# A change to a kernel

A Trainium2 kernel in raw Bass. Each change is traced through the code before it is run; then its result is given, and at the end why.

## The inputs

From the reference program:

~~~python
kernel_name = 'mk_flamingo_gated_d2_seqx_r4_70efb1'
~~~

The reference program's inputs, by name, type and shape:

~~~text
x: float32 [16, 256, 512]
ctx_2048: float32 [16, 256, 512]
g_xattn: float32 [2]
g_ffn: float32 [2]
L0_ffn_gate_w: float32 [2048, 512]
L0_ffn_up_w: float32 [2048, 512]
L0_ffn_down_w: float32 [512, 2048]
L1_xattn_decay: float32 []
L1_xattn_W_in: float32 [512, 512]
L1_xattn_b_in: float32 [512]
L1_xattn_W_out: float32 [512, 512]
L1_xattn_b_out: float32 [512]
L1_xattn_gamma: float32 [512]
L1_xattn_beta: float32 [512]
L1_ffn_gate_up_packed: int32 [2816, 64]
L1_ffn_gate_up_scales: float16 [4, 2816]
L1_ffn_down_packed: int32 [512, 176]
L1_ffn_down_scales: float16 [11, 512]
~~~

## The kernel

This version passes the check below. Parts that the changes do not touch are left out, as marked.

~~~python
from contextlib import ExitStack
import concourse.bass as bass
from concourse import mybir
from concourse.alu_op_type import AluOpType as ALU
F32 = mybir.dt.float32
F32R = mybir.dt.float32r
F16 = mybir.dt.float16
BF16 = mybir.dt.bfloat16
F8E5 = mybir.dt.float8e5
I32 = mybir.dt.int32
ACT = mybir.ActivationFunctionType
AX = mybir.AxisListType
P = 128
# ... lines 14 to 16 left out
WT_COLS = 3 * 512
CHUNK_TILES = 12
# ... lines 19 to 28 left out
        for lag, body in stages:
# ... lines 30 to 41 left out
def wait_item(eng, sem, n, back=0, per=1, of=None):
# ... lines 43 to 47 left out
def wait_slot(eng, sem, n, slot, slots, dmas=1):
# ... lines 49 to 51 left out
class Memory:
# ... lines 53 to 58 left out
    def sem(self, name):
        return self.ctx.enter_context(self.nc.semaphore(name))
    def sems(self, name, n):
        return [self.sem(f"{name}{i}") for i in range(n)]
def split_matmul(pe, out, stationary, moving, first, last):
    for n, (a, b) in enumerate(HIHI_HILO_LOHI):
        mm = pe.matmul(out, stationary[a], moving[b], start=first and n == 0, stop=last and n == 2)
    return mm
def ticks(n_ticks, stages):
    for t in range(n_ticks):
        for lag, count, body in stages:
            if 0 <= t - lag < count:
                body(t - lag)
def weight_place(W, i):
    c, kind, j = i // CHUNK_TILES, i % CHUNK_TILES // 4, i % 4
    at = kind * 512 + j * P
    return [w[:, c % 2, :, at:at + P] for w in W]
def attend(nc, io, shared, W):
    B, S, D = io["x"].shape
    ST, DB = S // P, D // P
    NX, NL, RING = 5, 4, 6
    NW = 2 * CHUNK_TILES
    NS = 512 // BLOCK
    with ExitStack() as ctx:
        m = Memory(nc, ctx)
        X = m.sbuf("x_tiles", [P, NX, ST, D])
        C = m.sbuf("ctx_tiles", [P, 2, ST, D])
        CT = m.sbuf("ctx_transposed", [P, DB, S])
        Q = m.sbuf("q", [P, ST, D])
        Qp = [m.sbuf(f"q_{s}", [P, ST, D], F32R) for s in ("hi", "lo")]
        Kp = [m.sbuf(f"k_{s}", [P, 2, ST, D], F32R) for s in ("hi", "lo")]
        Vp = [m.sbuf(f"vT_{s}", [P, 2, DB, S], F32R) for s in ("hi", "lo")]
        Ep = [m.sbuf(f"exp_{s}", [P, RING, D], F32R) for s in ("hi", "lo")]
        L = m.sbuf("w_tiles", [P, NL, 512])
# ... lines 93 to 106 left out
        WoutT = C[:].rearrange("p a t d -> p (a t) d")
        bin_, bout = m.sbuf("b_in_columns", [P, DB]), m.sbuf("b_out_row", [1, D])
        bw, sumw = m.sbuf("b_in_weighted", [P, DB]), m.sbuf("state_weight_sum", [P, 1])
        cw_rows, summ = Q[0:2 * B, 0], Q[0:B, 1]
# ... lines 111 to 117 left out
        x_loaded, x_stored = m.sems("x_loaded", 3), m.sems("x_stored", 2)
        c_loaded, ct_loaded = m.sems("c_loaded", 2), m.sem("ct_loaded")
        w_loaded = m.sems("w_loaded", NL)
# ... lines 121 to 126 left out
        q_ready, qhi_ready, qlo_ready = m.sem("q_ready"), m.sem("qhi_ready"), m.sem("qlo_ready")
        khi_ready, klo_ready = m.sem("khi_ready"), m.sem("klo_ready")
        vhi_ready, vlo_ready = m.sem("vhi_ready"), m.sem("vlo_ready")
# ... lines 130 to 134 left out
        w_turned, w_hi, w_lo = m.sem("w_turned"), m.sem("w_hi"), m.sem("w_lo")
# ... lines 136 to 142 left out
        x_out = shared["x1"].rearrange("(b t p) d -> b p t d", p=P, t=ST)
        w_in = io["w_tiles"].rearrange("(i p) d -> i p d", p=P)
        gates, ident = shared["gates"], shared["ident"]
# ... lines 146 to 157 left out
        def _(sp):
            def load_x(n):
                if n >= NX:
                    sp.wait_ge(x_stored[(n - NX) % 2], loaded_at(n - NX, 2))
# ... lines 162 to 172 stand in the diff
                    sp.wait_ge(w_turned, i - NL + 1)
                sp.dma_start(L[:, i % NL], w_in[i]).then_inc(w_loaded[i % NL], 16)
            def const(dst, src, loaded=consts_loaded):
                sp.dma_start(dst, src).then_inc(loaded, 16)
# ... lines 177 to 183 left out
            load_w(0)
            load_w(1)
            load_ct(0)
            load_c(1)
            const(gates[:, 0:2], io["g_xattn"].rearrange("(a n) -> a n", a=1).to_broadcast([P, 2]))
            const(gates[:, 2:4], io["g_ffn"].rearrange("(a n) -> a n", a=1).to_broadcast([P, 2]))
            load_w(2)
            load_x(2)
            load_w(3)
            next_w = NL
            for t in range(T_ALL):
                while next_w < min(NW, w_first(t + 2)):
                    load_w(next_w)
                    next_w += 1
                if 3 <= t + 2 < B:
                    load_x(t + 2)
                if 1 <= t - 1 < B:
                    load_ct(t - 1)
# ... lines 202 to 208 stand in the diff
                if t == B // 2:
                    const(WinT[:], io["W_inT"].rearrange("(e p) n -> p e n", p=P), projections_loaded)
                    const(bin_[:], io["b_in"], projections_loaded)
# ... lines 212 to 214 left out
            sp.dma_start(shared["summary"], summ).then_inc(summary_stored, 16)
# ... lines 216 to 219 left out
        def _(pool):
            pool.memset(ident[:], 0.0).then_inc(const_order, 1)
            pool.memset(shared["minus_half"][:], -0.5).then_inc(const_order, 1)
# ... lines 223 to 227 left out
            def rstd_of(n):
# ... lines 229 to 234 left out
                own_wait(pool, shared["passed_pool"])
                pool.tensor_scalar(veps[:], mv[:, h, :, 1], LN_EPS, float(D), ALU.add, ALU.mult).then_inc(rstd_order, 1)
                pool.tensor_scalar(minus_mean[:], mv[:, h, :, 0], -1.0, None, ALU.mult).then_inc(rstd_order, 1)
                pool.wait_ge(rstd_order, n * 3 + 2)
                pool.tensor_tensor(rstd[:, h], veps[:], shared["minus_half"][:, 0:ST], ALU.pow).then_inc(rstd_order, 1)
                pool.wait_ge(rstd_order, n * 3 + 3)
                pool.tensor_tensor(shift[:, h], minus_mean[:], rstd[:, h], ALU.mult).then_inc(shift_ready, 1)
# ... lines 242 to 255 stand in the diff
                pool.tensor_tensor(w, w, A[:, i % 2], ALU.subtract).then_inc(w_sub, 1)
                pool.wait_ge(w_sub, i + 1)
                wb = w.rearrange("p (k i) -> p k i", i=BLOCK)
                pool.tensor_tensor(wb, wb, w_scale[:, i % NL].unsqueeze(2).to_broadcast([P, NS, BLOCK]),
                                   ALU.mult).then_inc(w_back, 1)
            rstd_of(0)
            for t in range(T_ALL):
# ... lines 263 to 268 left out
                if at_tick(t - 1, 1) is not None:
# ... lines 270 to 272 left out
                if at_tick(t, 0) is not None:
                    w_values(at_tick(t, 0))
        @block.scalar
        def _(act):
            act.wait_ge(consts_loaded, 16 * CONSTS)
            act.activation(gates[:], gates[:], ACT.Tanh).then_inc(gates_ready, 1)
            act.activation(keep[0:1, 1:2], keep[0:1, 0:1], ACT.Sigmoid).then_inc(keep_ready, 1)
            def k_hi(n):
# ... lines 281 to 283 left out
                    act.wait_ge(cw_added, n - 1)
                act.activation(Kp[0][:, h], C[:, h], ACT.Copy).then_inc(khi_ready, 1)
            def norm(n, t):
# ... lines 287 to 293 stand in the diff
                act.wait_ge(q_ready, (n + 1) * ST)
                if n:
                    act.wait_ge(scores_ready, n * DB)
                act.activation(Qp[0][:], Q[:], ACT.Copy).then_inc(qhi_ready, 1)
# ... lines 298 to 302 left out
            def e_hi(n, e):
                h, at = n % 2, n * DB + e
                act.wait_ge(rz_ready, n * 2 + e // 2 + 1)
                if at >= RING:
                    before, k = divmod(at - RING, DB)
# ... lines 308 to 311 left out
                act.activation(Ep[0][:, at % RING], pS[e][:], ACT.Copy, scale=rz[:, h, e:e + 1]).then_inc(ehi_ready, 1)
            def v_hi(n):
# ... lines 314 to 317 left out
                act.activation(Vp[0][:, h], CT[:], ACT.Copy).then_inc(vhi_ready, 1)
            def w_absolute(i):
# ... lines 320 to 322 left out
                act.activation(A[:, i % 2], L[:, i % NL], ACT.Abs, scale=ROUNDER_GAIN).then_inc(w_abs, 1)
            def w_high(i):
                act.wait_ge(w_turned, i + 1)
                act.activation(weight_place(W, i)[0], pT[:].rearrange("p (k i) -> p k i", i=P), ACT.Copy).then_inc(w_hi, 1)
            for t in range(T_ALL):
# ... lines 328 to 345 left out
                if at_tick(t, 0) is not None:
# ... lines 347 to 356 left out
        def _(dve):
# ... lines 358 to 363 left out
            def norm_aggregate(n):
                if n >= 2:
                    dve.wait_ge(shift_ready, n - 1)
                for k in range(ST):
                    dve.wait_ge(stats_ready, n * ST + k + 1)
                    own_wait(dve, shared["passed_dve"])
# ... lines 370 to 373 left out
            def inverse_sums(n, pair):
                h = n % 2
                dve.wait_ge(exps_ready, n * DB + pair * 2 + 2)
                own_wait(dve, shared["passed_dve"])
                dve.reciprocal(rz[:, h, pair * 2:pair * 2 + 2], zsum[:, h, pair * 2:pair * 2 + 2]).then_inc(rz_ready, 1)
            def e_lo(n, e):
                h, at = n % 2, n * DB + e
                dve.wait_ge(ehi_ready, at + 1)
                dve.scalar_tensor_tensor(out=Ep[1][:, at % RING], in0=pS[e][:], scalar=rz[:, h, e:e + 1],
                                         in1=Ep[0][:, at % RING].bitcast(F32), op0=ALU.mult,
                                         op1=ALU.subtract).then_inc(elo_ready, 1)
# ... lines 385 to 389 left out
            def w_values(i):
# ... lines 391 to 399 left out
                dve.tensor_tensor(w, w, rinv.unsqueeze(2).to_broadcast([P, NS, BLOCK]), ALU.mult).then_inc(w_order, 1)
            def w_round(i):
# ... lines 402 to 404 left out
                dve.tensor_tensor(L[:, i % NL], L[:, i % NL], A[:, i % 2], ALU.add).then_inc(w_front, 1)
            def w_low(i):
                hi, lo = weight_place(W, i)
                dve.wait_ge(w_hi, i + 1)
                dve.tensor_tensor(lo, pT[:].rearrange("p (k i) -> p k i", i=P), hi.bitcast(F32), ALU.subtract).then_inc(w_lo, 1)
# ... lines 410 to 414 left out
            dve.tensor_tensor_scan(row[:, ::-1], keep[0:1, 1:2].to_broadcast([1, S]), ones[0:1, 0:1].to_broadcast([1, S]),
                                   0.0, ALU.mult, ALU.add).then_inc(row_ready, 1)
            dve.wait_ge(weights_psum, 1)
            dve.tensor_scalar(wcol[:], pT[:, 0:ST], 1.0 / S, None, ALU.mult).then_inc(weights_ready, 1)
# ... lines 419 to 423 left out
            for k in range(ST):
                dve.tensor_tensor(wsel[:, k, 2 * B + 1:2 * B + 2], wcol[:, k:k + 1],
                                  wsel[:, k, 2 * B:2 * B + 1].bitcast(F32), ALU.subtract).then_inc(wsel_ready, 1)
# ... lines 427 to 429 left out
            for t in range(T_ALL):
# ... lines 431 to 437 left out
                if at_tick(t - 2, 1) is not None:
# ... lines 439 to 447 left out
                if at_tick(t, 0) is not None:
# ... lines 449 to 452 left out
                if at_tick(t, 0) is not None:
                    w_round(at_tick(t, 0))
                if at_tick(t - 1, 0) is not None:
                    w_low(at_tick(t - 1, 0))
                if at_tick(t, 1) is not None:
# ... lines 458 to 460 left out
                if at_tick(t, 1) is not None:
                    w_round(at_tick(t, 1))
                if t == B:
# ... lines 464 to 467 left out
                    dve.tensor_scalar(bw[:], bin_[:], sumw[:, 0:1], None, ALU.mult).then_inc(states_ready, 1)
# ... lines 469 to 472 left out
                    dve.tensor_tensor(cw[:], cw[:], halves[:, :, :, 1], ALU.add).then_inc(cw_ready, 1)
                    dve.wait_ge(states_psum, 1)
                    dve.wait_ge(states_ready, 1)
                    for e in range(DB):
                        dve.tensor_scalar(states[:, e], pC[:, e * B:(e + 1) * B], bw[:, e:e + 1], None, ALU.add).then_inc(states_ready, 1)
# ... lines 478 to 480 left out
        def _(pe):
            pe.wait_ge(row_ready, 1)
            for k in range(ST):
                mm = pe.matmul(pT[:, k:k + 1], row[0:1, k * P:(k + 1) * P], ones[0:1, 0:1], start=True, stop=True)
            mm.then_inc(weights_psum, 1)
            pe.wait_ge(weights_ready, 1)
            for k in range(ST):
                mm = pe.matmul(pT[:, 8:9], ones[:], wcol[:, k:k + 1], start=k == 0, stop=k == ST - 1)
# ... lines 489 to 496 stand in the diff
                    for k in range(ST):
                        mm = split_matmul(pe, pS[e][:], [x[:, h, k, e * P:(e + 1) * P] for x in Kp],
                                          [x[:, k] for x in Qp], k == 0, k == ST - 1)
                    mm.then_inc(scores_ready, 1)
            def weigh_ctx(n):
                h, at = n % 2, 2 * B - 2 * n
                if n == 0:
                    pe.wait_ge(wsel_ready, 1 + 2 * ST)
                for k in range(ST):
                    for part in (0, 1):
                        mm = pe.matmul(pC[0:2 * B, :], wsel[:, k, at:at + 2 * B], Kp[part][:, h, k],
                                       start=n == 0 and k == 0 and part == 0, stop=n == B - 1 and k == ST - 1 and part == 1)
# ... lines 509 to 515 stand in the diff
                    for k in range(ST):
                        if e == 0 and n:
                            pe.wait_ge(out_added, (n - 1) * ST + k + 1)
                        mm = split_matmul(pe, pO[k][:], [v[:, h, e, k * P:(k + 1) * P] for v in Vp],
                                          [x[:, at % RING] for x in Ep], e == 0, e == DB - 1)
                        if e == DB - 1:
                            mm.then_inc(out_ready, 1)
                    if e < DB - 1:
                        mm.then_inc(e_used, 1)
            def turn_w(i):
# ... lines 526 to 529 left out
                else:
                    pe.wait_ge(w_lo, i)
                for k in range(DB):
                    mm = pe.transpose(pT[:, k * P:(k + 1) * P], L[:, i % NL, k * P:(k + 1) * P], ident[:])
                mm.then_inc(w_turned, 1)
            for t in range(T_ALL):
# ... lines 536 to 539 left out
                if at_tick(t - 1, 0) is not None:
# ... lines 541 to 543 left out
                if at_tick(t - 1, 1) is not None:
                    turn_w(at_tick(t - 1, 1))
                if t == B:
                    pe.wait_ge(rows_ready, 1)
                    pe.wait_ge(w_lo, NW)
                    for e in range(DB):
                        mm = pe.transpose(pT[:, e * 2 * B:(e + 1) * 2 * B], cw_rows[:, e * P:(e + 1) * P], ident[0:2 * B, 0:2 * B])
                    mm.then_inc(cw_turned, 1)
                    pe.wait_ge(projections_loaded, 16 * 4)
                    pe.wait_ge(cw_ready, 2)
                    for e in range(DB):
                        for h in range(DB):
                            mm = pe.matmul(pC[:, e * B:(e + 1) * B], WinT[:, h, e * P:(e + 1) * P], cw[:, h], start=h == 0, stop=h == DB - 1)
                    mm.then_inc(states_psum, 1)
                    pe.wait_ge(states_ready, 1 + DB)
                    for e in range(DB):
                        pe.matmul(pT[0:B, :], states[:, e], WoutT[:, e], start=e == 0, stop=False)
                    pe.matmul(pT[0:B, :], ones[0:1, 0:B], bout[:], start=False, stop=True).then_inc(summary_psum, 1)
def mx_ffn(nc, io, shared, Ws):
# ... lines 563 to 571 stand in the diff
    with ExitStack() as ctx:
        m = Memory(nc, ctx)
        XR = m.sbuf("x_residual", [P, D])
        XE = m.sbuf("x_quantised", [P, 2, D])
        V = m.sbuf("h_quantised", [P, 2, 512])
        A, A_x, A_w = (m.sbuf(f"{n}_rounders", [P, 512], BF16) for n in ("h", "x", "w2"))
        XT = [m.sbuf(f"xT_{s}", [P, 2, DB, P], F32R) for s in ("hi", "lo")]
        HT = [m.sbuf(f"hT_{s}", [P, KB, P], F32R) for s in ("hi", "lo")]
        L = m.sbuf("w_tiles2", [P, NL, 512])
        stats, mv = m.sbuf("ln_stats2", [P, 6]), m.sbuf("mean_var2", [P, 2])
        veps, minus_mean = m.sbuf("var_eps2", [P, 1]), m.sbuf("minus_mean2", [P, 1])
        rstd, shift = m.sbuf("rstd2", [P, 1]), m.sbuf("minus_mean_rstd2", [P, 1])
        h_scale, x_scale, w_scale = m.sbuf("h_scales", [P, 2, NS]), m.sbuf("x_scales", [P, 2, NS]), m.sbuf("w_scales2", [P, NL, NS])
        rinv = m.sbuf("scale_inverses", [P, 3, NS])
        pG = [m.psum(f"pGate{i}") for i in range(2)]
# ... lines 587 to 593 stand in the diff
        rstd_order, shift_ready = m.sem("rstd_order2"), m.sem("shift_ready2")
        normed = m.sem("normed")
        x_order, x_abs, x_max, x_front, x_sub, x_deq = (m.sem(f"x2_{n}") for n in ("order", "abs", "max", "front", "sub", "deq"))
        x_turned, x_hi, x_lo = m.sem("x_turned"), m.sem("x_hi"), m.sem("x_lo")
        gu_ready, silu_ready, h_ready = m.sem("gate_up_ready"), m.sem("silu_ready"), m.sem("h_ready")
        h_order, h_abs, h_max, h_front, h_sub, h_deq = (m.sem(f"h2_{n}") for n in ("order", "abs", "max", "front", "sub", "deq"))
        h_turned, h_hi, h_lo = m.sem("h_turned"), m.sem("h_hi"), m.sem("h_lo")
        w_order, w_abs, w_max, w_front, w_sub, w_deq = (m.sem(f"w2_{n}") for n in ("order", "abs", "max", "front", "sub", "deq"))
        w_turned, w_hi, w_lo = m.sem("w2_turned"), m.sem("w2_hi"), m.sem("w2_lo")
        down_done, y_added = m.sem("down_done"), m.sem("y_added")
        block = ctx.enter_context(nc.Block())
# ... lines 605 to 615 stand in the diff
            dve.wait_ge(order, n * 4 + 1)
            dve.tensor_scalar(scale, scale, 1.0 / FP8_MAX, SCALE_MIN, ALU.mult, ALU.max).then_inc(order, 1)
            dve.wait_ge(order, n * 4 + 2)
            dve.reciprocal(inverse, scale).then_inc(order, 1)
            dve.wait_ge(order, n * 4 + 3)
            dve.tensor_tensor(Vb, Vb, inverse.unsqueeze(2).to_broadcast([P, NS, BLOCK]), ALU.mult).then_inc(order, 1)
        def quantise_round(dve, absolute, largest, front, n, V_, A_):
# ... lines 623 to 625 left out
            dve.tensor_tensor(V_, V_, A_, ALU.add).then_inc(front, 1)
        def quantise_back(pool, front, sub, deq, n, V_, A_, scale):
            Vb = V_.rearrange("p (k i) -> p k i", i=BLOCK)
            pool.wait_ge(front, n + 1)
            pool.tensor_tensor(V_, V_, A_, ALU.subtract).then_inc(sub, 1)
            pool.wait_ge(sub, n + 1)
            pool.tensor_tensor(Vb, Vb, scale.unsqueeze(2).to_broadcast([P, NS, BLOCK]), ALU.mult).then_inc(deq, 1)
        @block.sync
        def _(sp):
            def load_early(v):
                if v >= 2:
# ... lines 637 to 650 stand in the diff
                for part in (0, 1):
# ... lines 652 to 661 stand in the diff
                if n >= NL:
                    sp.wait_ge(w_turned, n - NL + 1)
                sp.dma_start(L[:, n % NL], w_in[i]).then_inc(w_loaded[n % NL], 16)
            load_early(0)
            load_early(1)
            load_w(FIRST_W)
            load_w(FIRST_W + 1)
            load_residual(0)
            for u in range(first, last):
                if u % 2 and 0 <= (u + 1) // 2 < NT:
# ... lines 672 to 691 stand in the diff
                mm.then_inc(turned, 1)
            def pX_free():
                if user:
                    pe.wait_ge(*user.pop())
            def turn_x(v):
                pe.wait_ge(x_deq, v + 1)
                pX_free()
                turn(pX, XE[:, v % 2], x_turned)
                user.append((x_lo, v + 1))
            def turn_w(i):
                n = i - FIRST_W
                pe.wait_ge(w_deq, n + 1)
                pX_free()
# ... lines 705 to 726 stand in the diff
                if u:
# ... lines 728 to 742 stand in the diff
                    turn_h(u - 3)
                if 0 <= u - 4 < NU:
                    down(u - 4)
                if u % 2 and 0 <= (u + 1) // 2 < NT:
                    turn_x((u + 1) // 2)
                if 0 <= u < NU:
                    gate_up(u)
                if w_at(u, 2) is not None:
                    turn_w(w_at(u, 2))
        @block.scalar
        def _(act):
            def silu(u):
                act.wait_ge(gu_ready, u + 1)
# ... lines 756 to 758 left out
            def h_high(u):
                act.wait_ge(h_turned, u + 1)
                if u:
                    act.wait_ge(down_done, u)
                act.activation(HT[0][:], pH[:].rearrange("p (k i) -> p k i", i=P), ACT.Copy).then_inc(h_hi, 1)
# ... lines 764 to 768 left out
            def norm(v):
                act.wait_ge(shift_ready, v + 1)
                act.activation(XE[:, v % 2], XE[:, v % 2], ACT.Identity, bias=shift[:, 0:1], scale=rstd[:, 0:1]).then_inc(normed, 1)
            def x_absolute(v):
                act.wait_ge(x_order, (v + 1) * 4)
                if v:
                    act.wait_ge(x_sub, v)
                act.activation(A_x[:], XE[:, v % 2], ACT.Abs, scale=ROUNDER_GAIN).then_inc(x_abs, 1)
# ... lines 777 to 783 stand in the diff
                n = i - FIRST_W
                act.wait_ge(w_order, (n + 1) * 4)
                if n:
                    act.wait_ge(w_sub, n)
                act.activation(A_w[:], L[:, n % NL], ACT.Abs, scale=ROUNDER_GAIN).then_inc(w_abs, 1)
            def w_high(i):
                act.wait_ge(w_turned, i - FIRST_W + 1)
                act.activation(weight_place(Ws[1], i)[0], pX[:].rearrange("p (k i) -> p k i", i=P), ACT.Copy).then_inc(w_hi, 1)
            for u in range(first, last):
                if 0 <= u - 1 < NU:
                    silu(u - 1)
                if w_at(u, 3) is not None:
                    w_high(w_at(u, 3))
                if 0 <= u - 3 < NU:
                    h_high(u - 3)
                if u % 2 and 0 <= (u + 3) // 2 < NT:
                    norm((u + 3) // 2)
                if 0 <= u - 1 < NU:
                    h_absolute(u - 1)
                if u % 2 and 0 <= (u + 1) // 2 < NT:
                    x_high((u + 1) // 2)
                if u % 2 and 0 <= (u + 3) // 2 < NT:
                    x_absolute((u + 3) // 2)
                if w_at(u, 0) is not None:
                    w_absolute(w_at(u, 0))
        @block.vector
        def _(dve):
            def norm_stats(v):
                dve.wait_ge(xe_loaded[v % 2], 16 * (v // 2 + 1))
                if v:
                    dve.wait_ge(shift_ready, v)
                dve.bn_stats(stats[:], XE[:, v % 2]).then_inc(stats_ready, 1)
                dve.wait_ge(stats_ready, v + 1)
                own_wait(dve, shared["passed_dve"])
                dve.bn_aggr(mv[:], stats[:]).then_inc(mv_ready, 1)
            def x_values(v):
                dve.wait_ge(normed, v + 1)
                quantise_front(dve, x_order, v, XE[:, v % 2], x_scale[:, v % 2], rinv[:, 1])
            def x_round(v):
                quantise_round(dve, x_abs, x_max, x_front, v, XE[:, v % 2], A_x[:])
            def x_low(v):
                dve.wait_ge(x_hi, v + 1)
                dve.tensor_tensor(XT[1][:, v % 2], pX[:].rearrange("p (k i) -> p k i", i=P),
                                  XT[0][:, v % 2].bitcast(F32), ALU.subtract).then_inc(x_lo, 1)
            def hidden(u):
                V_ = V[:, u % 2]
                dve.wait_ge(silu_ready, u + 1)
                dve.tensor_tensor(V_, V_, pU[u % 2][:], ALU.mult).then_inc(h_ready, 1)
# ... lines 832 to 835 left out
            def h_low(u):
                dve.wait_ge(h_hi, u + 1)
                dve.tensor_tensor(HT[1][:], pH[:].rearrange("p (k i) -> p k i", i=P), HT[0][:].bitcast(F32),
                                  ALU.subtract).then_inc(h_lo, 1)
            def w_values(i):
                n = i - FIRST_W
                dve.wait_ge(w_loaded[n % NL], 16 * (n // NL + 1))
                quantise_front(dve, w_order, n, L[:, n % NL], w_scale[:, n % NL], rinv[:, 2])
            def w_round(i):
                n = i - FIRST_W
                quantise_round(dve, w_abs, w_max, w_front, n, L[:, n % NL], A_w[:])
            def w_low(i):
                hi, lo = weight_place(Ws[1], i)
# ... lines 849 to 858 stand in the diff
                if 0 <= u - 1 < NU:
                    hidden(u - 1)
                if 0 <= u - 3 < NU:
                    h_low(u - 3)
                if 0 <= u - 1 < NU:
                    h_round(u - 1)
                if u % 2 == 0:
                    if 0 <= (u + 2) // 2 < NT:
# ... lines 867 to 879 stand in the diff
                    w_round(w_at(u, 1))
        @block.gpsimd
        def _(pool):
            def rstd_of(v):
# ... lines 884 to 887 left out
                own_wait(pool, shared["passed_pool"])
                pool.tensor_scalar(veps[:], mv[:, 1:2], LN_EPS, None, ALU.add).then_inc(rstd_order, 1)
                pool.tensor_scalar(minus_mean[:], mv[:, 0:1], -1.0, None, ALU.mult).then_inc(rstd_order, 1)
                pool.wait_ge(rstd_order, v * 3 + 2)
                pool.tensor_tensor(rstd[:], veps[:], shared["minus_half"][:, 0:1], ALU.pow).then_inc(rstd_order, 1)
                pool.wait_ge(rstd_order, v * 3 + 3)
                pool.tensor_tensor(shift[:], minus_mean[:], rstd[:], ALU.mult).then_inc(shift_ready, 1)
            for u in range(first, last):
                if 0 <= u - 1 < NU:
                    quantise_back(pool, h_front, h_sub, h_deq, u - 1, V[:, (u - 1) % 2], A[:], h_scale[:, (u - 1) % 2])
                if u % 2 == 0:
                    v = (u + 2) // 2
                    if 0 <= v < NT:
                        quantise_back(pool, x_front, x_sub, x_deq, v, XE[:, v % 2], A_x[:], x_scale[:, v % 2])
                    if 0 <= (u + 4) // 2 < NT:
                        rstd_of((u + 4) // 2)
                if w_at(u, 1) is not None:
                    n = w_at(u, 1) - FIRST_W
                    quantise_back(pool, w_front, w_sub, w_deq, n, L[:, n % NL], A_w[:], w_scale[:, n % NL])
def fp4_ffn(nc, io, shared, Wp, out):
    B = shared["summary"].shape[0]
    T, D = shared["x2"].shape
    F = io["fp4_inner"]
    DB, FB = D // P, F // P
    GT = 512 // P
    NG = T // (GT * P)
    GB = B // NG
    U = 2
    RING = 3
    USES = FB * DB + GT
    assert USES % RING == 0
    BLOCK_COLS = 2 * DB * P + D
    CH = 512
# ... lines 921 to 924 left out
    with ExitStack() as ctx:
# ... lines 926 to 932 left out
        Z = m.sbuf("z_group", [P, GT, D])
        summ = m.sbuf("summary_bc", [P, GB, D])
        gamma, beta = m.sbuf("gamma_bc", [P, D]), m.sbuf("beta_bc", [P, D])
        XT = [m.sbuf(f"x3T_{s}", [P, U, DB, GT * P], F32R) for s in ("hi", "lo")]
# ... lines 937 to 939 left out
        HT = [m.sbuf(f"h3_{s}", [P, 2, GT * P], F32R) for s in ("hi", "lo")]
# ... lines 941 to 946 left out
        pY = [m.psum(f"p3Y{i}") for i in range(GT)]
        shift_loaded = m.sem("shift_loaded")
        words_loaded, scales_loaded = m.sems("words_loaded", 2), m.sems("scales_loaded", 2)
# ... lines 950 to 955 left out
        x_loaded, stored = m.sems("x3_loaded", U), m.sems("x3_stored", U)
# ... lines 957 to 960 left out
        x_turned, x_hi, x_lo = m.sem("x3_turned"), m.sem("x3_hi"), m.sem("x3_lo")
        gu_ready, silu_ready, h_ready = m.sem("gu3_ready"), m.sem("silu3_ready"), m.sem("h3_ready")
        h_hi, h_lo, down_done = m.sem("h3_hi"), m.sem("h3_lo"), m.sem("down3_done")
        squared, meps_ready, rrms_ready, grms_ready = (m.sem(n) for n in ("squared", "meps_r", "rrms_r", "grms_r"))
        y_added = m.sem("y3_added")
        block = ctx.enter_context(nc.Block())
        gates, minus_half = shared["gates"], shared["minus_half"]
        x_in = shared["x2"].rearrange("(g t p) d -> g p t d", p=P, t=GT)
        x_out = out.rearrange("b (t p) d -> (b t) p d", p=P).rearrange("(g t) p d -> g p t d", t=GT)
        def gate_w(part, g, b, up):
            at = b * 2 * CH + g * P if part else b * BLOCK_COLS + (up * DB + g) * P
# ... lines 972 to 978 left out
        def parity(slot, b):
# ... lines 980 to 1000 left out
        def _(sp):
# ... lines 1002 to 1051 left out
        def _(dve):
# ... lines 1053 to 1158 left out
            def add_y(n, slot):
                wait_item(dve, rrms_ready, n)
                dve.tensor_scalar(grms[:], rrms[:], gates[:, 3:4], None, ALU.mult).then_inc(grms_ready, 1)
                wait_item(dve, grms_ready, n)
                for t in range(GT):
                    dve.scalar_tensor_tensor(out=X[:, slot, t], in0=pY[t][:], scalar=grms[:, t:t + 1], in1=X[:, slot, t],
                                             op0=ALU.mult, op1=ALU.add).then_inc(y_added, 1)
# ... lines 1166 to 1183 left out
        def _(pool):
# ... lines 1185 to 1208 left out
            def w_lo(i):
# ... lines 1210 to 1228 left out
        def _(act):
# ... lines 1230 to 1258 left out
            def w_hi(i):
# ... lines 1260 to 1278 left out
        def _(pe):
            def gate(n, slot, b, groups):
# ... lines 1281 to 1285 left out
                for g in groups:
# ... lines 1287 to 1291 left out
                    for part in (0, 1):
                        mm = pe.matmul(ring(b * DB + g)[:], gate_w(0, g, b, 0), XT[part][:, slot, g],
                                       start=part == 0, stop=part == 1)
                    mm.then_inc(group_ready, 1)
            def up(n, slot, b):
# ... lines 1297 to 1303 left out
                for g in range(DB):
                    mm = split_matmul(pe, pU[:], [gate_w(s, g, b, 1) for s in (0, 1)],
                                      [x[:, slot, g] for x in XT], g == 0, g == DB - 1)
                mm.then_inc(gu_ready, 1)
            def down(n, slot, b, tiles):
# ... lines 1309 to 1311 left out
                for t in tiles:
                    if b == 0:
                        wait_item(pe, y_added, n, back=1, per=GT, of=t)
                    mm = split_matmul(pe, pY[t][:], [x[:, h, t * P:(t + 1) * P] for x in HT],
# ... lines 1316 to 1318 left out
            def turn(n, slot):
                wait_item(pe, normed, n, per=3)
                for t in range(GT):
# ... lines 1322 to 1327 left out
                    for g in range(DB):
                        mm = pe.transpose(bank[:, g * P:(g + 1) * P], Z[:, t, g * P:(g + 1) * P], shared["ident"][:])
# ... lines 1330 to 1348 left out
def fp4_layer(nc, io, shared, out):
    D, F = shared["x2"].shape[1], io["fp4_inner"]
# ... lines 1351 to 1355 left out
def build(nc, io, out, debug=None):
    B, S, D = io["x"].shape
    T = B * S
    with ExitStack() as ctx:
        m = Memory(nc, ctx)
        shared = {
            "gates": m.sbuf("tanh_gates", [P, 4]), "ident": m.sbuf("identity", [P, P]),
            "minus_half": m.sbuf("minus_half", [P, 4]),
            **{f"passed_{e}": m.sem(f"passed_{e}") for e in ("sp", "dve", "pool")},
            "x1": nc.dram_tensor("x_after_attention", [T, D], F32, kind="Internal").ap(),
            "xm": nc.dram_tensor("x_after_half_ffn", [T, D], F32, kind="Internal").ap(),
            "x2": nc.dram_tensor("x_after_mx_ffn", [T, D], F32, kind="Internal").ap(),
            "xT": [nc.dram_tensor(f"x_quantisedT_{s}", [T // P, P, D], F32, kind="Internal").ap() for s in ("hi", "lo")],
            "summary": nc.dram_tensor("summary", [B, D], F32, kind="Internal").ap(),
        }
        with ExitStack() as weights:
            w = Memory(nc, weights)
            W = [[w.sbuf(f"mx_w{pair}_{s}", [P, 2, 4, WT_COLS], F32R, side="right") for s in ("hi", "lo")] for pair in range(1)]
# ... lines 1374 to 1377 left out
def kernel(**inputs):
# ... lines 1379 to 1382 left out
    D = a["x"].shape[-1]
# ... lines 1384 to 1413 left out
~~~

## The check

Each version is built for the chip and then run in the instruction-level simulator with its race detector on. The run must end, and the outputs must be finite and agree with the reference within bounds. A version can fail by a data race, a semaphore race, a deadlock, NaN or inf, wrong values, a read of memory that it has not written, or a refusal by the build. The simulator fills memory that was never written with NaN and refuses most reads of bytes that still belong to an earlier tile. The race detector takes semaphore waits and drains, with what follows from them, as order. Queue order serves between TensorE's matmuls and transposes, except in the row-tile case below; on another engine it does not order a compute instruction's write after an earlier compute instruction's read, whatever the distance. It also counts as data races, when nothing orders them, two engines on one PSUM bank and 32-partition quadrant, reads included; two matmuls from different row tiles of one tiling mode into one bank and quadrant; and two Pool instructions in which different Q7 cores both read or both write the same 16 partitions, the cores being counted from each operand's start partition. A wait on an engine's compute instruction covers its earlier compute instructions. Most reads of SBUF or PSUM bytes last written under another tensor's name are refused, padding included.

## Change 1, to the kernel above

~~~diff
--- before.py
+++ after.py
@@ -162,11 +162,11 @@
                 sp.dma_start(X[:, n % NX], x_in[n]).then_inc(x_loaded[n % 3], 16)
             def load_c(n):
                 if n >= 2:
-                    sp.wait_ge(klo_ready, n - 1)
+                    sp.wait_ge(klo_ready, (n - 1) * ST)
                 sp.dma_start(C[:, n % 2], c_in[n]).then_inc(c_loaded[n % 2], 16)
             def load_ct(n):
                 if n >= 1:
-                    sp.wait_ge(vlo_ready, n)
+                    sp.wait_ge(vlo_ready, n * 2)
                 sp.dma_start(CT[:], ct_in[n]).then_inc(ct_loaded, 16)
             def load_w(i):
                 if i >= NL:
@@ -202,7 +202,7 @@
                 if 2 <= t + 2 < B:
                     load_c(t + 2)
                 if t == B:
-                    sp.wait_ge(klo_ready, B)
+                    sp.wait_ge(klo_ready, B * ST)
                     const(WoutT, io["W_outT"].rearrange("(e p) n -> p e n", p=P), projections_loaded)
                 if 0 <= t - 2 < B:
                     store_x(t - 2)
@@ -242,14 +242,17 @@
             def k_lo(n):
                 h = n % 2
                 pool.wait_ge(khi_ready, n + 1)
-                pool.tensor_tensor(Kp[1][:, h], C[:, h], Kp[0][:, h].bitcast(F32), ALU.subtract).then_inc(klo_ready, 1)
+                for k in range(ST):
+                    pool.tensor_tensor(Kp[1][:, h, k], C[:, h, k], Kp[0][:, h, k].bitcast(F32), ALU.subtract).then_inc(klo_ready, 1)
             def q_lo(n):
                 pool.wait_ge(qhi_ready, n + 1)
-                pool.tensor_tensor(Qp[1][:], Q[:], Qp[0][:].bitcast(F32), ALU.subtract).then_inc(qlo_ready, 1)
+                for k in range(ST):
+                    pool.tensor_tensor(Qp[1][:, k], Q[:, k], Qp[0][:, k].bitcast(F32), ALU.subtract).then_inc(qlo_ready, 1)
             def v_lo(n):
                 h = n % 2
                 pool.wait_ge(vhi_ready, n + 1)
-                pool.tensor_tensor(Vp[1][:, h], CT[:], Vp[0][:, h].bitcast(F32), ALU.subtract).then_inc(vlo_ready, 1)
+                for half in (slice(0, 2), slice(2, 4)):
+                    pool.tensor_tensor(Vp[1][:, h, half], CT[:, half], Vp[0][:, h, half].bitcast(F32), ALU.subtract).then_inc(vlo_ready, 1)
             def w_values(i):
                 w = L[:, i % NL]
                 pool.wait_ge(w_front, i + 1)
@@ -287,7 +290,7 @@
                 h = n % 2
                 act.wait_ge(shift_ready, n + 1)
                 if n:
-                    act.wait_ge(qlo_ready, n)
+                    act.wait_ge(qlo_ready, n * ST)
                 act.activation(Q[:, t], X[:, n % NX, t], ACT.Identity, bias=shift[:, h, t:t + 1],
                                scale=rstd[:, h, t:t + 1]).then_inc(q_ready, 1)
             def q_hi(n):
@@ -489,8 +492,8 @@
             mm.then_inc(weights_psum, 1)
             def scores(n):
                 h = n % 2
-                pe.wait_ge(klo_ready, n + 1)
-                pe.wait_ge(qlo_ready, n + 1)
+                pe.wait_ge(klo_ready, (n + 1) * ST)
+                pe.wait_ge(qlo_ready, (n + 1) * ST)
                 for e in range(DB):
                     if n:
                         pe.wait_ge(elo_ready, (n - 1) * DB + e + 1)
@@ -509,7 +512,7 @@
                 mm.then_inc(cw_added, 1)
             def out(n):
                 h = n % 2
-                pe.wait_ge(vlo_ready, n + 1)
+                pe.wait_ge(vlo_ready, (n + 1) * 2)
                 for e in range(DB):
                     at = n * DB + e
                     pe.wait_ge(elo_ready, at + 1)
@@ -563,9 +566,17 @@
     D = shared["x1"].shape[1]
     T = shared["x1"].shape[0]
     NT, DB, KB = T // P, D // P, 512 // P
-    NV = 2 * NT
-    NU = 2 * NV
-    HALF = NU // 2
+    EARLY = NT // 2
+    visits = [(t, (0, 1)) for t in range(NT)]
+    visits += [(t, (2,)) for t in range(EARLY)] + [(t, (2, 3)) for t in range(EARLY, NT)] + [(t, (3,)) for t in range(EARLY)]
+    NV = len(visits)
+    units = [(v, c) for v, (_, chunks) in enumerate(visits) for c in chunks]
+    NU = len(units)
+    first_unit = [units.index((v, chunks[0])) for v, (_, chunks) in enumerate(visits)]
+    last_unit = [units.index((v, chunks[-1])) for v, (_, chunks) in enumerate(visits)]
+    visit_ending = {u: v for v, u in enumerate(last_unit)}
+    source_visit = [max((w for w in range(v) if visits[w][0] == t), default=None) for v, (t, _) in enumerate(visits)]
+    final_visit = [all(w <= v for w in range(NV) if visits[w][0] == t) for v, (t, _) in enumerate(visits)]
     NS = 512 // BLOCK
     FIRST_W, LAST_W = 2 * CHUNK_TILES, 4 * CHUNK_TILES
     NL = 2
@@ -587,7 +598,7 @@
         pU = [m.psum(f"pUp{i}") for i in range(2)]
         pY = [m.psum(f"pY{i}") for i in range(2)]
         pH, pX = m.psum("pHT"), m.psum("pXT")
-        xe_loaded, xr_loaded, xr_stored = m.sems("xe_loaded", 2), m.sem("xr_loaded"), m.sem("xr_stored")
+        xe_loaded, xr_loaded, xr_stored = m.sems("xe_loaded", 2), m.sems("xr_loaded", 2), m.sems("xr_stored", 2)
         xt_loaded, xt_stored = m.sems("xt_loaded", 2), m.sems("xt_stored", 2)
         w_loaded = m.sems("w2_loaded", NL)
         stats_ready, mv_ready = m.sem("stats_ready2"), m.sem("mv_ready2")
@@ -605,11 +616,17 @@
         gates, ident = shared["gates"], shared["ident"]
         w_in = io["w_tiles"].rearrange("(i p) d -> i p d", p=P)
         first, last = -4, NU + 6
-        def rows(v):
-            return slice(v % NT * P, (v % NT + 1) * P)
+        def rows(t):
+            return slice(t * P, (t + 1) * P)
+        def residual(v):
+            return XR[:] if v < NT else XE[:, v % 2]
+        def times(v):
+            return 16 * (v // 2 + 1)
+        W_SPAN = first_unit[NT + EARLY] - 4
+        w_base = {i: (i - FIRST_W) * W_SPAN // (LAST_W - FIRST_W) for i in range(FIRST_W, LAST_W)}
+        w_tile_at = {u: i for i, u in w_base.items()}
         def w_at(u, lag):
-            i = FIRST_W + (u - lag) // 2
-            return i if (u - lag) % 2 == 0 and FIRST_W <= i < LAST_W else None
+            return w_tile_at.get(u - lag)
         def quantise_front(dve, order, n, V_, scale, inverse):
             Vb = V_.rearrange("p (k i) -> p k i", i=BLOCK)
             dve.tensor_reduce(scale, Vb, AX.X, ALU.max, apply_absolute_value=True).then_inc(order, 1)
@@ -637,14 +654,20 @@
                     sp.wait_ge(x_turned, v - 1)
                 sp.dma_start(XE[:, v % 2], shared["x1"][rows(v), :]).then_inc(xe_loaded[v % 2], 16)
             def load_residual(v):
-                if v:
-                    sp.wait_ge(xr_stored, 16 * v)
+                if 1 <= v < NT:
+                    sp.wait_ge(xr_stored[(v - 1) % 2], times(v - 1))
+                elif v >= NT + 2:
+                    sp.wait_ge(xr_stored[v % 2], times(v - 2))
+                elif v >= NT:
+                    sp.wait_ge(x_turned, NT)
+                if v >= NT:
+                    sp.wait_ge(xr_stored[source_visit[v] % 2], times(source_visit[v]))
                 source = shared["x1"] if v < NT else shared["xm"]
-                sp.dma_start(XR[:], source[rows(v), :]).then_inc(xr_loaded, 16)
+                sp.dma_start(residual(v), source[rows(visits[v][0]), :]).then_inc(xr_loaded[v % 2], 16)
             def store_residual(v):
                 sp.wait_ge(y_added, v + 1)
-                target = shared["xm"] if v < NT else shared["x2"]
-                sp.dma_start(target[rows(v), :], XR[:]).then_inc(xr_stored, 16)
+                target = shared["x2"] if final_visit[v] else shared["xm"]
+                sp.dma_start(target[rows(visits[v][0]), :], residual(v)).then_inc(xr_stored[v % 2], 16)
             def spill(v):
                 sp.wait_ge(x_hi, v + 1)
                 sp.wait_ge(x_lo, v + 1)
@@ -652,10 +675,10 @@
                     sp.dma_start(shared["xT"][part][v].rearrange("p (k i) -> p k i", i=P), XT[part][:, v % 2].bitcast(F32))\
                         .then_inc(xt_stored[v % 2], 16)
             def reload(v):
-                sp.wait_ge(gu_ready, 2 * (v - 2) + 2)
+                sp.wait_ge(gu_ready, last_unit[v - 2] + 1)
                 sp.wait_ge(xt_stored[v % 2], 16 * NT)
                 for part in (0, 1):
-                    sp.dma_start(XT[part][:, v % 2].bitcast(F32), shared["xT"][part][v % NT].rearrange("p (k i) -> p k i", i=P))\
+                    sp.dma_start(XT[part][:, v % 2].bitcast(F32), shared["xT"][part][visits[v][0]].rearrange("p (k i) -> p k i", i=P))\
                         .then_inc(xt_loaded[v % 2], 16)
             def load_w(i):
                 n = i - FIRST_W
@@ -672,20 +695,26 @@
                     if (u + 1) // 2 + 2 < NT:
                         load_early((u + 1) // 2 + 2)
                     spill((u + 1) // 2)
-                if u % 2 == 0:
-                    if NT <= u // 2 + 1 < NV:
-                        reload(u // 2 + 1)
-                    if 0 <= (u - 6) // 2 < NV:
-                        store_residual((u - 6) // 2)
-                        if (u - 6) // 2 + 1 < NV:
-                            load_residual((u - 6) // 2 + 1)
-                    i = w_at(u, 2)
-                    if i is not None and i + NL < LAST_W:
-                        load_w(i + NL)
-            sp.wait_ge(xr_stored, 16 * NV)
+                v = visit_ending.get(u - 1)
+                if v is not None and NT <= v + 2 < NV:
+                    reload(v + 2)
+                v = visit_ending.get(u - 5)
+                if v is not None:
+                    if v >= NT - 1 and v + 2 < NV:
+                        load_residual(v + 2)
+                    store_residual(v)
+                    if v + 1 < NT:
+                        load_residual(v + 1)
+                if u == first_unit[NT] - 2:
+                    load_residual(NT)
+                i = w_at(u, 2)
+                if i is not None and i + NL < LAST_W:
+                    load_w(i + NL)
+            for parity in (0, 1):
+                sp.wait_ge(xr_stored[parity], times(NV - 2 + (NV + parity) % 2))
         @block.tensor
         def _(pe):
-            user = []
+            user, seen = [], set()
             def turn(target, source, turned):
                 for k in range(DB):
                     mm = pe.transpose(target[:, k * P:(k + 1) * P], source[:, k * P:(k + 1) * P], ident[:])
@@ -705,22 +734,23 @@
                 turn(pX, L[:, n % NL], w_turned)
                 user.append((w_lo, n + 1))
             def gate_up(u):
-                v, c = u // 2, u % 2
-                W = Ws[u // HALF]
-                if c == 0 and v < NT:
+                v, c = units[u]
+                W = Ws[c // 2]
+                if u == first_unit[v] and v < NT:
                     pe.wait_ge(x_hi, v + 1)
                     pe.wait_ge(x_lo, v + 1)
-                elif c == 0:
+                elif u == first_unit[v]:
                     pe.wait_ge(xt_loaded[v % 2], 32 * ((v - NT) // 2 + 1))
-                if u in (HALF, HALF + 1):
-                    pe.wait_ge(w_hi, (c + 1) * CHUNK_TILES)
-                    pe.wait_ge(w_lo, (c + 1) * CHUNK_TILES)
+                if c >= 2 and c not in seen:
+                    seen.add(c)
+                    pe.wait_ge(w_hi, (c - 1) * CHUNK_TILES)
+                    pe.wait_ge(w_lo, (c - 1) * CHUNK_TILES)
                 if u >= 2:
                     pe.wait_ge(h_ready, u - 1)
                 for out, at in ((pG[u % 2], 0), (pU[u % 2], 512)):
                     for k in range(DB):
                         mm = split_matmul(pe, out[:], [x[:, v % 2, k] for x in XT],
-                                          [w[:, c, k, at:at + 512] for w in W], k == 0, k == DB - 1)
+                                          [w[:, c % 2, k, at:at + 512] for w in W], k == 0, k == DB - 1)
                 mm.then_inc(gu_ready, 1)
             def turn_h(u):
                 pe.wait_ge(h_deq, u + 1)
@@ -728,15 +758,15 @@
                     pe.wait_ge(h_lo, u)
                 turn(pH, V[:, u % 2], h_turned)
             def down(u):
-                v, c = u // 2, u % 2
-                W = Ws[u // HALF]
+                v, c = units[u]
+                W = Ws[c // 2]
                 pe.wait_ge(h_hi, u + 1)
                 pe.wait_ge(h_lo, u + 1)
-                if c == 0 and v >= 2:
+                if u == first_unit[v] and v >= 2:
                     pe.wait_ge(y_added, v - 1)
                 for k in range(KB):
-                    mm = split_matmul(pe, pY[v % 2][:], [h[:, k] for h in HT], [w[:, c, k, 1024:1536] for w in W],
-                                      c == 0 and k == 0, c == 1 and k == KB - 1)
+                    mm = split_matmul(pe, pY[v % 2][:], [h[:, k] for h in HT], [w[:, c % 2, k, 1024:1536] for w in W],
+                                      u == first_unit[v] and k == 0, u == last_unit[v] and k == KB - 1)
                 mm.then_inc(down_done, 1)
             for u in range(first, last):
                 if 0 <= u - 3 < NU:
@@ -777,7 +807,7 @@
             def x_high(v):
                 act.wait_ge(x_turned, v + 1)
                 if v >= 2:
-                    act.wait_ge(gu_ready, 2 * (v - 2) + 2)
+                    act.wait_ge(gu_ready, last_unit[v - 2] + 1)
                     act.wait_ge(xt_stored[v % 2], 32 * (v // 2))
                 act.activation(XT[0][:, v % 2], pX[:].rearrange("p (k i) -> p k i", i=P), ACT.Copy).then_inc(x_hi, 1)
             def w_absolute(i):
@@ -849,10 +879,10 @@
                 dve.wait_ge(w_hi, i - FIRST_W + 1)
                 dve.tensor_tensor(lo, pX[:].rearrange("p (k i) -> p k i", i=P), hi.bitcast(F32), ALU.subtract).then_inc(w_lo, 1)
             def add_y(v):
-                dve.wait_ge(down_done, 2 * v + 2)
-                dve.wait_ge(xr_loaded, 16 * (v + 1))
-                dve.scalar_tensor_tensor(out=XR[:], in0=pY[v % 2][:], scalar=gates[:, 2:3],
-                                         in1=XR[:], op0=ALU.mult, op1=ALU.add).then_inc(y_added, 1)
+                dve.wait_ge(down_done, last_unit[v] + 1)
+                dve.wait_ge(xr_loaded[v % 2], times(v))
+                dve.scalar_tensor_tensor(out=residual(v), in0=pY[v % 2][:], scalar=gates[:, 2:3],
+                                         in1=residual(v), op0=ALU.mult, op1=ALU.add).then_inc(y_added, 1)
             for u in range(first, last):
                 if w_at(u, 3) is not None:
                     w_low(w_at(u, 3))
@@ -867,13 +897,13 @@
                         x_round((u + 2) // 2)
                     if 0 <= (u + 4) // 2 < NT:
                         norm_stats((u + 4) // 2)
-                    if 0 <= (u - 6) // 2 < NV:
-                        add_y((u - 6) // 2)
                 else:
                     if 0 <= (u + 3) // 2 < NT:
                         x_values((u + 3) // 2)
                     if 0 <= (u + 1) // 2 < NT:
                         x_low((u + 1) // 2)
+                if u - 5 in visit_ending:
+                    add_y(visit_ending[u - 5])
                 if w_at(u, 0) is not None:
                     w_values(w_at(u, 0))
                 if w_at(u, 1) is not None:
~~~

### Trace

1. Hunks in order.
   - Attention SP, Pool, ACT and PE hunks: `klo_ready` and `qlo_ready` now count ST per item, `vlo_ready` two per item. The Pool subtractions on Kp[1], Qp[1] and Vp[1] are cut into slices.
   - `mx_ffn` head: visit tables `visits`, `units`, `first_unit`, `last_unit`, `visit_ending`, `source_visit`, `final_visit`.
   - Semaphores: `xr_loaded` and `xr_stored` become pairs.
   - `residual(v)` is XR for v < NT, else XE[:, v % 2]. `times(v)` is 16*(v//2+1). `w_at` uses a table.
   - SP: `load_residual`, `store_residual`, `reload` and the issue loop. The closing wait covers both parities.
   - PE: `gate_up` and `down` by units; weight waits by chunk.
   - ACT `x_high` waits on `last_unit`. DVE `add_y` and its place in the loop change.

2. Attention counts. With D = 512 implied by `pS` and the 512-wide tiles, and ST = 4 from `qlo_ready` counts, is every consumer scaled? `load_c(n)` waits (n-1)*ST: for n = 2 that is 4, item 0 complete. `load_ct(n)` waits n*2. `norm` waits n*ST before rewriting Q, `scores` waits (n+1)*ST, `out` waits (n+1)*2, and the W_out load waits B*ST. The Vp halves 0:2 and 2:4 cover DB = 4. All the printed consumers agree. Each sliced instruction keeps the full 128 partitions, so each Q7 core stays on its own 16.

3. Visit tables. There are NT visits of chunks (0,1), EARLY of (2), NT-EARLY of (2,3) and EARLY of (3). NV = 2*NT + EARLY and NU = 4*NT. T is B*S with S = 4*128, so NT = 4B is even. Then visit t, NT+t and 2*NT+t share a parity, so `source_visit[v] % 2` equals v % 2. `first_unit[NT]` is 2*NT, and `last_unit[v]` is 2v+1 for v < NT and 2*NT + (v-NT) for the early visits.

4. Reload of XT. `reload(v)` waits `gu_ready` for the last unit of v-2, then `xt_stored[v % 2]` at 16*NT, which is NT/2 visits times two DMAs times 16. `gate_up` waits 32*((v-NT)//2+1) on `xt_loaded`: visit NT wants 32, NT+2 wants 64. The counts match, and the tile read is `visits[v][0]`.

5. Weights. W_SPAN spreads 24 tiles over 2*NT+EARLY-4 steps. For B = 4, NT = 16, that is 36 steps, a base gap of 1 or 2, so no two tiles share a step. Could a gap of 1 block ACT against DVE through `A_w`? `w_absolute(n)` needs `w_sub` n, made by Pool after `w_round(n-1)`, whose own `w_abs` came one step before. There is no cycle. Chunk 2 waits 12 tiles and chunk 3 waits 24, matching the `weight_place` slots.

6. XE reuse. `load_residual(NT)` runs at SP step u = 2*NT-2 and waits `x_turned` at NT. The last `turn_x(NT-1)` is at PE step 2*NT-3, after Pool, ACT and DVE have finished with XE through `x_deq`. That access is closed by `sp.wait_ge(x_turned, NT)`.

7. Residual loads before NT. SP handles the end of v at u = 2v+6: store v, then load v+1. Load NT-2 comes at v = NT-3, u = 2*NT, which is later than load NT at u = 2*NT-2. Both increment `xr_loaded[0]`. `add_y(NT-2)` waits times(NT-2) = 16*NT/2. Loads 0, 2, ..., NT-4 supply 16*(NT/2-1), and load NT supplies the missing 16. So can the wait pass without load NT-2? In count it can: load NT is issued before load NT-2, and its 16 can fill the count in place of load NT-2's. The Trainium skill's DMA page warns that two DMAs in flight on one semaphore let a wait be filled by the wrong one. This leaves an unguarded read of XR. Whether the values suffer depends on timing, since two units of matmuls lie between the two `add_y` calls.

8. Residual loads from NT on. The SP loop reads:
   `if v >= NT - 1 and v + 2 < NV: load_residual(v + 2)` and then `store_residual(v)`.
   At v = NT-1 the load is of NT+1. It takes the branch `elif v >= NT: sp.wait_ge(x_turned, NT)`, then times(1) on `xr_stored[1]`, both long met. The store of NT-1 follows.
   At v = NT, u = 2*NT+5, the load is of NT+2. It takes `elif v >= NT + 2: sp.wait_ge(xr_stored[v % 2], times(v - 2))`, that is `xr_stored[0]` at times(NT) = 16*(NT/2+1).

9. Which increments can reach that value? Even stores issued so far are 0, 2, ..., NT-2, NT/2 of them, totalling 16*NT/2. The next increment of `xr_stored[0]` belongs to `store_residual(NT)`, which is the statement after the load on the same SP program. With NT = 16 the wait wants 144 and the semaphore can hold only 128. No other engine stores a residual, and SP cannot pass its own wait. The condition v+2 < NV holds here, since NV is 2*NT+EARLY.

10. Does the rest stop with it? `add_y(NT)` can run, since load NT came early, and `add_y(NT+1)` as well. `add_y(NT+2)` waits for `xr_loaded[0]` at times(NT+2), whose load is stuck behind SP's wait. DVE stops there, PE stops on `xt_loaded[1]`, and SP never reaches the closing waits. The block cannot end on any schedule.

11. Remaining places. `down` for a single-unit visit waits y_added v-1 and starts and stops the PSUM group at the same unit. `add_y` moved to `u - 5` follows `down` at u-4. The final wait, `times(NV - 2 + (NV + parity) % 2)`, names the last visit of each parity. These close.

12. Weighing. Two faults stand. The shared `xr_loaded[0]` count between loads NT and NT-2 is an earlier hazard that the detector could name as a semaphore race or a data race on XR. SP waiting for visit NT's store before issuing that store is a self-block that every schedule meets. The certain one ranks first: the forecast is that the run does not end.

Verdict before the run: it deadlocks (chance of passing: 3 in 100).

### Result

The version failed with a data race.

~~~text
RaceCondition: Single-core race (core 0)
READ(x_residual) without proper synchronization with prior op WRITE(x_residual) that updates xr_loaded0 to 272, but this READ only waited on xr_loaded0 >= 256. The prior op is SDMA packets on HWDGE queue of SP (qSPDynamicHW) engines 0,1,2,3,4,5,6,7,8,9,10,11,12,13,14,15 (#279 on engine 0).
Prior Instruction I-3866 :  SP DMACopy wait:S[xr_stored1]>=240 out=[dt.float32@x_residual_set:[[512, 128], [1, 512]]] in=[dt.float32@x_after_attention_set+1966080:[[512, 128], [1, 512]]] queue=qSPDynamicHW mode=Copy oob_is_err=True cce_op=AluOpType.bypass single_packet=False ant_dge_precooked=True  update:S[xr_loaded0]+=16
Current Instruction I-14219 : DVE TensorScalarPtr wait:S[xr_loaded0]>=256 out=[dt.float32@x_residual_set:[[512, 128], [1, 512]]] in=[dt.float32@pY0_set:[[512, 128], [1, 512]], dt.float32@tanh_gates_set+2:[[4, 128], [1, 1]], dt.float32@x_residual_set:[[512, 128], [1, 512]]] op0=AluOpType.mult reverse0=False op1=AluOpType.add reverse1=False apply_transpose=False is_tensor_scalar_addr=False is_scalar_tensor_tensor=True is_tensor_tensor_scan=False negate_second_output=False  update:S[y_added]++1
~~~

## Trying a fix

Step 7 found this. With NT = 32, the prior DMA is load 30 (offset 1966080 is row 3840); load 32 supplied the 256 on `xr_loaded0` for which `add_y(30)` waits. Loads 33 and 31 repeat the slip; steps 8 to 10's self-block needs store before load.

~~~diff
--- before.py
+++ after.py
@@ -657,5 +657,5 @@
                 if 1 <= v < NT:
                     sp.wait_ge(xr_stored[(v - 1) % 2], times(v - 1))
-                elif v >= NT + 2:
+                elif v >= NT + 1:
                     sp.wait_ge(xr_stored[v % 2], times(v - 2))
                 elif v >= NT:
@@ -701,11 +701,9 @@
                 v = visit_ending.get(u - 5)
                 if v is not None:
-                    if v >= NT - 1 and v + 2 < NV:
-                        load_residual(v + 2)
                     store_residual(v)
                     if v + 1 < NT:
                         load_residual(v + 1)
-                if u == first_unit[NT] - 2:
-                    load_residual(NT)
+                    if v >= NT - 2 and v + 2 < NV:
+                        load_residual(v + 2)
                 i = w_at(u, 2)
                 if i is not None and i + NL < LAST_W:
~~~

Each load v+2 now follows SP's wait for `add_y(v)`, so it cannot fill that visit's count, and store v is issued before load v+2 waits for it. The wait at NT+1 also orders store NT+1 after store NT-1 on `xr_stored[1]`. Load NT moves to step 2*NT+2, still before `add_y(NT)` at 2*NT+5. The later visits have not yet been exercised, so a hidden fault there is the main risk. Chance of passing: 86 in 100.

The patched version passed the check.

The run confirms that the version passes with both hunks. It was not run on a chip. The patch cures the reported fault and the self-block of steps 8 to 10, and keeps the visit tables. It gives up an overlap: load 32 starts later, and load 33 waits for store 31 to land. The branch change `elif v >= NT + 1:` was not tested alone, so its need is not proven. No printed place remains to mend.

## Why change 1 failed

The message states the rule, which is also in the Trainium skill's page on DMA.

Before the change, each load waited for the previous store, `16 * v`, so one load was outstanding.

A chip can be harmed: the same page reports stale reads when two in-flight DMAs share a semaphore. Whether this pair's timing gives one is not run.

The trace in hindsight. Step 7 reached the reported fault. Step 12 misranked it: "an earlier hazard that the detector could name", set below the self-block as merely possible. That rank was not checked. SP program order always puts load NT before load NT-2, while `add_y(NT-2)` sits at u = 2*NT+2 = 66 and SP's self-block at u = 2*NT+5 = 69. Step numbers of two engines are not an order by themselves, but SP reaches step 69 only past `store_residual(NT-2)`, whose wait on `y_added` needs that `add_y`. So the racing read comes before the self-block.

Steps 8 and 12 missed the second pair: load 33 is issued after load 31 with no wait for it to land, and its increments on `xr_loaded[1]` can fill the count of 256 for which `add_y(31)` waits.

Steps 8 to 10 name a real second fault, which no run reported, because the race ended the failing run. The patched version does not have it, since `store_residual(v)` now comes first.

Steps 5 and 9 took NT = 16 as an example. With NT = 32, step 9's 144 and 128 are 272 and 256, and step 5's span is 76 steps, with gaps of 3 or 4. Step 2's ST = 4, on which steps 3 and 5 build, is false as well. `WoutT` views C as 2*ST blocks and is loaded with the DB = 4 blocks of W_outT, so ST is 2. Step 2's count for n = 2 is then 2, S is 2*128, and NT is 2B with B = 16; NT is still even, so the parity in step 3 holds.

To carry over. When a change issues a DMA early on a semaphore that counts a sequence of loads, check whether its increments can fill the wait for another load that has not landed, whether that load is issued later or earlier. When two faults are found, compare where each engine's program meets them before ranking a later hang above an earlier race.
